# A change to a kernel

A Trainium2 kernel in Tile for eight cores. Each change is traced through the code before it is run; then its result is given, and at the end why.

## The inputs

From the reference program:

~~~python
kernel_name = 'mk_conv_attn_hybrid_d2_conv_nhwc96_acec33'
~~~

The reference program's inputs, by name, type and shape, before any split over the cores:

~~~text
x: bfloat16 [8, 64, 64, 96]
L0_conv_in_proj_w: bfloat16 [384, 96]
L0_conv_conv_w: bfloat16 [192, 1, 3, 3]
L0_conv_conv_b: bfloat16 [192]
L0_conv_x_proj_w: bfloat16 [4, 38, 192]
L0_conv_dt_proj_w: bfloat16 [4, 192, 6]
L0_conv_dt_proj_b: bfloat16 [4, 192]
L0_conv_A_logs: bfloat16 [768, 16]
L0_conv_Ds: bfloat16 [768]
L0_conv_ln_g: bfloat16 [192]
L0_conv_ln_b: bfloat16 [192]
L0_conv_out_proj_w: bfloat16 [96, 192]
L1_attn_Wqkv: bfloat16 [96, 288]
L1_attn_bqkv: bfloat16 [288]
L1_attn_Wff: bfloat16 [96, 96]
L1_attn_bff: bfloat16 [96]
L1_ffn_W1: bfloat16 [384, 96]
L1_ffn_b1: bfloat16 [384]
L1_ffn_W2: bfloat16 [96, 384]
L1_ffn_b2: bfloat16 [96]
~~~

## The kernel

This version passes the check below. Parts that the changes do not touch are left out, as marked.

~~~python
import concourse.bass as bass
from concourse import mybir
from concourse.masks import make_identity
BF = mybir.dt.bfloat16
F16 = mybir.dt.float16
F32 = mybir.dt.float32
U16 = mybir.dt.uint16
ACT = mybir.ActivationFunctionType
OP = mybir.AluOpType
AX = mybir.AxisListType
PSUM = bass.MemoryType.PSUM
DRAM = bass.MemoryType.DRAM
L = 4096
HL = 2048
D = 192
def input_shard_spec():
    return {"x": (("core_a", "core_b", "hbm"), None, None, None)}
def bc(ap, shape):
    return ap.to_broadcast(shape)
def kernel(tc, ins, outs):
    nc = tc.nc
    x_d = ins["x"][0].rearrange("h w c -> (h w) c")
    out_d = outs[0]
    from contextlib import ExitStack
    with ExitStack() as top:
        cst = top.enter_context(tc.tile_pool(name="cst", bufs=1))
        drm = top.enter_context(tc.tile_pool(name="drm", bufs=1, space=DRAM))
        main_stack = top.enter_context(ExitStack())
        identf = cst.tile([128, 128], F32, name="identf")
        make_identity(nc, identf[:])
        ident = cst.tile([128, 128], BF, name="ident")
        nc.vector.tensor_copy(ident[:], identf[:])
        sel = cst.tile([128, 16, 8, 16], BF, name="sel")
        nc.gpsimd.tensor_copy(
            sel[:], bc(ident[:].rearrange("p (g j) -> p g j", g=16).unsqueeze(3), [128, 16, 8, 16]))
        self_f = cst.tile([128, 8], F32, name="self_f")
        nc.vector.tensor_reduce(self_f[:], identf[:].rearrange("p (j n) -> p j n", n=16), axis=AX.X, op=OP.add)
        selY = cst.tile([128, 8], BF, name="selY")
        nc.vector.tensor_copy(selY[:], self_f[:])
        eighth = cst.tile([128, 128], BF, name="eighth")
        nc.vector.memset(eighth[:], 0.125)
        mhalf = cst.tile([128, 32], F32, name="mhalf")
        nc.vector.memset(mhalf[:], -0.5)
        acol = cst.tile([128, 96], F32, name="acol")
        dtb = cst.tile([128, 6], F32, name="dtb")
        wbcA = cst.tile([128, 4, 256], BF, name="wbcA")
        wbcB = cst.tile([128, 2, 256], BF, name="wbcB")
        wdA = cst.tile([128, 4, 128], BF, name="wdA")
        wdB = cst.tile([128, 2, 128], BF, name="wdB")
        wdA2 = cst.tile([128, 2, 128], BF, name="wdA2")
        wdB2 = cst.tile([128, 128], BF, name="wdB2")
        diagA = cst.tile([128, 128], BF, name="diagA")
        diagB = cst.tile([128, 64], BF, name="diagB")
        def quant(v):
            u = v.bitcast(U16)
            nc.vector.tensor_scalar(out=u, in0=u, scalar1=3221225472.0, scalar2=3221225472.0, op0=OP.add,
                                    op1=OP.subtract)
        idh = cst.tile([128, 128], F16, name="idh")
        nc.gpsimd.tensor_copy(idh[:], identf[:])
        wo1 = cst.tile([128, 96], BF, name="wo1")
        wo2 = cst.tile([64, 96], BF, name="wo2")
        lgf = cst.tile([128, 4], F32, name="lgf")
        wq = cst.tile([97, 288], BF, name="wq")
        wff = cst.tile([96, 96], BF, name="wff")
        bff = cst.tile([1, 96], BF, name="bff")
        wqTb = cst.tile([96, 97], BF, name="wqTb")
        maskb = cst.tile([96, 96], BF, name="maskb")
        w1T = cst.tile([96, 384], F16, name="w1T")
        w2T = cst.tile([128, 3, 96], F16, name="w2T")
        b1q = cst.tile([128, 3], F32, name="b1q")
        b2q = cst.tile([128, 96], F16, name="b2q")
        wzT = cst.tile([96, 192], BF, name="wzT")
        y13D = drm.tile([L, D], BF, name="y13D")
        xnD = drm.tile([96, L], BF, name="xnD")
        duD = [[drm.tile([128, L], BF, name=f"duD{p}{t}") for t in range(3)] for p in range(2)]
        big = main_stack.enter_context(tc.tile_pool(name="big", bufs=1))
        X13A = big.tile([128, 2, HL], BF, name="X13A", tag="xb0")
        X13B = big.tile([128, 2, HL], BF, name="X13B", tag="xb1")
        X02A = big.tile([128, 2, HL], BF, name="X02A")
        X02B = big.tile([128, 2, HL], BF, name="X02B")
        with tc.tile_pool(name="pro", bufs=1) as pro, tc.tile_pool(name="pps", bufs=1, space=PSUM) as pps:
            xl = pro.tile([128, 4, 8, 96], BF, name="xl")
# ... lines 83 to 85 left out
            winA = pro.tile([128, 96], BF, name="winA")
            winB = pro.tile([128, 96], BF, name="winB")
            wz1 = pro.tile([128, 96], BF, name="wz1")
            wz2 = pro.tile([64, 96], BF, name="wz2")
# ... lines 90 to 96 left out
            cwA = pro.tile([128, 9], BF, name="cwA")
            cwB = pro.tile([128, 9], BF, name="cwB")
# ... lines 99 to 102 left out
            cb16 = pro.tile([128, 2], BF, name="cb16")
# ... lines 104 to 106 left out
            cbf = pro.tile([128, 2], F32, name="cbf")
            nc.vector.tensor_copy(cbf[:], cb16[:])
            def prep_tail_weights():
                wo = pro.tile([96, D], BF, name="wo")
                nc.gpsimd.dma_start(out=wo[:], in_=ins["L0_conv_out_proj_w"][:, :])
                lgb = pro.tile([128, 4], BF, name="lgb")
# ... lines 113 to 118 left out
                for a, n, w in ((0, 128, wo1), (128, 64, wo2)):
                    p = pps.tile([128, 96], BF, name="wtp", tag="tp", bufs=2)
# ... lines 121 to 126 left out
                qtp = pps.tile([96, 97], BF, name="qtp", tag="tp", bufs=2)
                nc.tensor.transpose(qtp[:], wq[:, 0:96], ident[0:97, 0:97])
                nc.vector.tensor_copy(wqTb[:], qtp[:])
                e6 = pro.tile([6, 6, 16], F32, name="e6")
                nc.vector.tensor_copy(e6[:], bc(identf[0:6, 0:6].unsqueeze(2), [6, 6, 16]))
                mkp = pps.tile([96, 96], F32, name="mkp", tag="tp", bufs=2)
# ... lines 133 to 135 left out
                w1 = pro.tile([128, 3, 96], BF, name="w1")
                nc.gpsimd.dma_start(out=w1[:], in_=ins["L1_ffn_W1"].rearrange("(a p) c -> p a c", p=128))
                w2 = pro.tile([96, 384], BF, name="w2")
                nc.gpsimd.dma_start(out=w2[:], in_=ins["L1_ffn_W2"][:, :])
                b1 = pro.tile([128, 3], BF, name="b1")
                nc.gpsimd.dma_start(out=b1[:], in_=ins["L1_ffn_b1"].rearrange("(a p) -> p a", p=128))
                b2 = pro.tile([128, 96], BF, name="b2")
                nc.gpsimd.dma_start(out=b2[:], in_=ins["L1_ffn_b2"].rearrange("(o d) -> o d", o=1).to_broadcast([128, 96]))
                b1h = pro.tile([128, 3], F16, name="b1h")
# ... lines 145 to 149 left out
                for a in range(3):
                    p = pps.tile([96, 128], BF, name="w1p", tag="tp", bufs=2)
                    nc.tensor.transpose(p[:], w1[:, a, :], ident[:])
                    nc.vector.tensor_copy(w1T[:, 128 * a:128 * a + 128], p[:])
                    p = pps.tile([128, 96], BF, name="w2p", tag="tp", bufs=2)
# ... lines 155 to 158 left out
            xp = pro.tile([96, 66, 66], BF, name="xp")
# ... lines 160 to 162 left out
            for q in range(4):
                for jg in range(2):
                    tp = pps.tile([96, 4, 128], BF, name="tp", tag="tp", bufs=2)
                    for j in range(4):
                        nc.tensor.transpose(tp[:, j, :], xl[:, q, 4 * jg + j, :], ident[:])
                    for j in range(4):
                        eng = nc.vector.tensor_copy if j % 2 else nc.scalar.copy
                        eng(xpv[:, q, 4 * jg + j], tp[:, j, :].rearrange("c (h w) -> c h w", w=8))
            st = pro.tile([96, 8, 6], F32, name="st")
            for i in range(8):
                nc.vector.bn_stats(st[:, i, :], xp[:, 1 + 8 * i:9 + 8 * i, 1:65])
            mv = pro.tile([96, 2], F32, name="mv")
            nc.vector.bn_aggr(mv[:], st[:].rearrange("p a b -> p (a b)"))
            ms = pro.tile([96, 2], F32, name="ms")
# ... lines 177 to 179 left out
            e3 = pro.tile([32, 32, 3], F32, name="e3")
            nc.vector.tensor_copy(e3[:], bc(identf[0:32, 0:32].unsqueeze(2), [32, 32, 3]))
            gmp = pps.tile([96, 96], F32, name="gmp", tag="tp", bufs=2)
            e3f = e3[:].rearrange("p a b -> p (a b)")
            nc.tensor.matmul(gmp[:], e3f, e3f, start=True, stop=True)
            gm = pro.tile([96, 96], F32, name="gm")
            nc.vector.tensor_copy(gm[:], gmp[:])
            gsp = pps.tile([96, 2], F32, name="gsp", tag="tp", bufs=2)
            nc.tensor.matmul(gsp[:], gm[:], ms[:], start=True, stop=True)
            gs = pro.tile([96, 2], F32, name="gs")
            nc.vector.tensor_scalar(out=gs[:], in0=gsp[:], scalar1=1.0 / 3.0, scalar2=None, op0=OP.mult)
            gv = pro.tile([96, 4], F32, name="gv")
            nc.vector.tensor_tensor(out=gv[:, 0:1], in0=gs[:, 0:1], in1=gs[:, 0:1], op=OP.mult)
            nc.vector.tensor_tensor(out=gv[:, 1:2], in0=gs[:, 1:2], in1=gv[:, 0:1], op=OP.subtract)
            nc.vector.tensor_scalar(out=gv[:, 1:2], in0=gv[:, 1:2], scalar1=0.0, scalar2=None, op0=OP.max)
            nc.vector.tensor_scalar(out=gv[:, 1:2], in0=gv[:, 1:2], scalar1=1e-5, scalar2=None, op0=OP.add)
            nc.gpsimd.tensor_tensor(out=gv[:, 2:3], in0=gv[:, 1:2], in1=mhalf[0:96, 0:1], op=OP.pow)
            nc.vector.tensor_scalar(out=xp[:, 1:65, 1:65], in0=xp[:, 1:65, 1:65], scalar1=gs[:, 0:1],
                                    scalar2=gv[:, 2:3], op0=OP.subtract, op1=OP.mult)
            wt = pro.tile([96, 18, 128], BF, name="wt")
            for t, (w_, c_) in enumerate(((winA, cwA), (winB, cwB))):
                sc = pro.tile([128, 9, 96], BF, name="sc", tag="sc", bufs=2)
                nc.vector.tensor_tensor(out=sc[:], in0=bc(w_[:].unsqueeze(1), [128, 9, 96]),
                                        in1=bc(c_[:].unsqueeze(2), [128, 9, 96]), op=OP.mult)
                for q in range(3):
                    wp = pps.tile([96, 3, 128], BF, name="wp", tag="tp", bufs=2)
                    for i in range(3):
                        nc.tensor.transpose(wp[:, i, :], sc[:, 3 * q + i, :], ident[:])
                    nc.vector.tensor_copy(wt[:, 9 * t + 3 * q:9 * t + 3 * q + 3, :], wp[:])
            zp = pps.tile([96, 192], BF, name="zp", tag="tp", bufs=2)
# ... lines 210 to 212 left out
            xn = pro.tile([96, 4, 8, 128], BF, name="xn")
# ... lines 214 to 217 left out
            def prep_scalars():
                al = pro.tile([96, 128], BF, name="al")
                nc.sync.dma_start(out=al[:], in_=ins["L0_conv_A_logs"].rearrange("(q j) n -> q (j n)", j=8))
                alp = pps.tile([128, 96], BF, name="alp", tag="tp", bufs=2)
                nc.tensor.transpose(alp[:], al[:], ident[0:96, 0:96])
                nc.scalar.activation(acol[:], alp[:], ACT.Exp)
                nc.vector.tensor_scalar(out=acol[:], in0=acol[:], scalar1=-1.0, scalar2=None, op0=OP.mult)
                db = ins["L0_conv_dt_proj_b"].rearrange("k d -> d k")
                dt16 = pro.tile([128, 6], BF, name="dt16")
# ... lines 227 to 232 left out
                ds16 = pro.tile([128, 8], BF, name="ds16")
# ... lines 234 to 236 left out
                dsum = pro.tile([128, 2], F32, name="dsum")
# ... lines 238 to 240 left out
            def prep_proj():
                rbc = pro.tile([38, 2, 8, 16], BF, name="rbc")
# ... lines 243 to 245 left out
                rd = pro.tile([38, 4, 192], BF, name="rd")
                nc.gpsimd.memset(rd[:], 0.0)
                dtl = pro.tile([128, 4, 6], BF, name="dtl")
                dtl2 = pro.tile([64, 4, 6], BF, name="dtl2")
# ... lines 250 to 252 left out
                for k in range(4):
                    dp = pps.tile([6, 192], BF, name="dp", tag="tp", bufs=2)
# ... lines 255 to 257 left out
                xpw = pro.tile([38, 4, 256], BF, name="xpw")
# ... lines 259 to 262 left out
                for k in range(4):
                    ph, hi = (0, k // 2) if k % 2 == 1 else (1, k // 2)
                    for t in range(2):
                        wx = pps.tile([128, 448], F32, name="wx", tag="cv", bufs=4)
# ... lines 267 to 278 left out
            for hb in range(8):
# ... lines 280 to 284 left out
                for t, (xo, xs) in enumerate(((X02A, X13A), (X02B, X13B))):
                    cp = pps.tile([128, 512], F32, name="cp", tag="cv", bufs=4)
# ... lines 287 to 298 left out
        wk = ws.enter_context(tc.tile_pool(name="wk", bufs=1, reuse_waits="tile"))
        mps = ws.enter_context(tc.tile_pool(name="mps", bufs=1, space=PSUM, reuse_waits="tile"))
        KS = ((1, 3), (0, 2))
        state = [dict(B=[None, None], C=[None, None], D=[None] * 3, T=[None, None]) for _ in range(2)]
        XS = ((X13A, X13B), (X02A, X02B))
        SLOT = {(0, "B", 0): "B0", (0, "B", 1): "B1", (0, "C", 0): "C0", (0, "C", 1): "C1",
# ... lines 305 to 308 left out
        def flat(t):
            return t[:].rearrange("p e i -> p (e i)")
        def array(ph, kind, i):
            if state[ph][kind][i] is None:
                state[ph][kind][i] = big.tile([128, L], BF, name=f"{kind}{ph}{i}", tag=SLOT[ph, kind, i])
            return state[ph][kind][i]
        def xpart(ph):
            r = slice(64 * ph, 64 * ph + 64)
            return r, flat(XS[ph][0]), flat(XS[ph][1])
        def task_bc(ph, kind, i, e, hh, eng="act"):
            k, j = KS[ph][i], "BC".index(kind)
            r, XAf, XBf = xpart(ph)
            dst = array(ph, kind, i)
            c0 = HL * e + 1024 * hh
            rp = mps.tile([128, 1024], F32, name="rp", tag="rep", bufs=2)
            for c in range(2):
                s = slice(c0 + 512 * c, c0 + 512 * c + 512)
                o = rp[:, 512 * c:512 * c + 512]
                nc.tensor.matmul(o, wbcA[:, k, 128 * j:128 * j + 128], XAf[:, s], start=True, stop=False)
                nc.tensor.matmul(o, wbcB[r, k // 2, 128 * j:128 * j + 128], XBf[r, s], start=False, stop=True)
            if eng == "act":
                nc.scalar.copy(dst[:, c0:c0 + 1024], rp[:])
            else:
                nc.vector.tensor_copy(dst[:, c0:c0 + 1024], rp[:])
        def task_d(ph, t, e, hh, eng):
            r, XAf, XBf = xpart(ph)
            dl = array(ph, "D", t)
            if t < 2:
                k = KS[ph][t]
                w1, w2, bcol = wdA[:, k, :], wdB[r, k // 2, :], k
            else:
                w1, w2, bcol = wdA2[:, ph, :], wdB2[r, :], 4 + ph
            c0 = HL * e + 1024 * hh
            s = slice(c0, c0 + 1024)
            hold = []
            def one():
                rp = mps.tile([128, 1024], F32, name="rp", tag="rep", bufs=2)
                for c in range(2):
                    q = slice(c0 + 512 * c, c0 + 512 * c + 512)
                    o = rp[:, 512 * c:512 * c + 512]
                    nc.tensor.matmul(o, w1, XAf[:, q], start=True, stop=False)
                    nc.tensor.matmul(o, w2, XBf[r, q], start=False, stop=True)
                nc.scalar.activation(dl[:, s], rp[:], ACT.Softplus, bias=dtb[:, bcol:bcol + 1])
            def two():
                du = wk.tile([128, 1024], BF, name="dut", tag="tmp", bufs=2)
                eng.tensor_tensor(out=du[:], in0=dl[:, s], in1=(XAf if t < 2 else XBf)[:, s], op=OP.mult)
                hold.append(du)
            def three():
                nc.sync.dma_start(out=duD[ph][t][:, 2048 * hh + 1024 * e:2048 * hh + 1024 * e + 1024], in_=hold[0][:])
            return one, two, three
        def task_t(ph, which, e, c, eng):
            t = e if which == 0 else 2
            s = slice(HL * e + 512 * c, HL * e + 512 * c + 512)
            hold = []
            def one():
                tmp = wk.tile([128, 2, 512], BF, name="tt", tag="tmp", bufs=2)
                p0 = 2048 * (c // 2) + 1024 * e + 512 * (c % 2)
                nc.sync.dma_start(out=tmp[:, 0, :], in_=duD[ph][t][:, p0:p0 + 512])
                eng.tensor_tensor(out=tmp[:, 1, :], in0=state[ph]["B"][e][:, s], in1=state[ph]["C"][e][:, s], op=OP.mult)
                hold.append(tmp)
            def two():
                tmp = hold[0]
                dst = array(ph, "T", which)
                ps = mps.tile([128, 1024], F32, name="rp", tag="rep", bufs=2)
                nc.tensor.matmul(ps[:, 0:512], eighth[:], tmp[:, 1, :], start=True, stop=True)
                nc.vector.tensor_tensor(out=dst[:, s], in0=ps[:, 0:512], in1=tmp[:, 0, :], op=OP.mult)
            return one, two
        ysbs = [big.tile([128, 32, D], BF, name="ysb13", tag="ysb"), None]
# ... lines 377 to 386 left out
        N = len(halves)
        NP = N // 2
        def rep_exp(u, es, dst):
            lhs, sc, Dv, o = u["rep"]
            rp = mps.tile([128, 1024], F32, name="rp", tag="rep", bufs=2)
            for c in range(2):
                for q, e in enumerate(es):
                    nc.tensor.matmul(rp[:, 512 * c:512 * c + 512], lhs, Dv[:, e, o + 512 * c:o + 512 * c + 512],
                                     start=(q == 0), stop=(q == len(es) - 1))
            nc.scalar.activation(dst[:], rp[:], ACT.Exp, scale=sc)
        def stage_a(h):
            u = halves[h]
            ph, g, d, hh = u["ph"], u["g"], u["d"], u["hh"]
            S = state[ph]
            k = KS[ph][d]
            t = d if g < 16 else 2
            r = g if g < 16 else (g - 16) + 8 * d
            o = 1024 * hh
            du = wk.tile([128, 2, 1024], BF, name="du", tag="du", bufs=3)
            nc.sync.dma_start(out=du[:].rearrange("p e i -> p (e i)"),
                              in_=bc(duD[ph][t][8 * r:8 * r + 8, 2 * o:2 * o + 2048].unsqueeze(1), [8, 16, 2048]))
            b = wk.tile([128, 2, 1024], BF, name="b", tag="b", bufs=3)
            Bv = S["B"][d][:].rearrange("p (e i) -> p e i", e=2)
            (nc.vector if h < 2 else nc.gpsimd).tensor_tensor(out=b[:], in0=du[:], in1=Bv[:, :, o:o + 1024], op=OP.mult)
            u["rep"] = (sel[:, r].rearrange("p j n -> p (j n)"), acol[:, k * 24 + g:k * 24 + g + 1],
                        S["D"][t][:].rearrange("p (e i) -> p e i", e=2), o)
            as_ = wk.tile([128, 1024], BF, name="as_", tag="as", bufs=2)
            P = wk.tile([128, 1024], BF, name="P", tag="P", bufs=4)
            rep_exp(u, (1 - d,), as_)
            rep_exp(u, (0, 1), P)
            u.update(b=b, as_=as_, P=P)
        def stage_a2(h):
            u = halves[h]
            u["af"] = wk.tile([128, 1024], BF, name="af", tag="af", bufs=4)
            rep_exp(u, (u["d"],), u["af"])
        def stage_m2(h):
            u = halves[h]
            m2 = wk.tile([128, 1024], BF, name="m2", tag="m2", bufs=2)
            nc.vector.tensor_tensor(out=m2[:], in0=u["as_"][:], in1=u["b"][:, u["d"]], op=OP.mult)
            u["m2"] = m2
        def stage_s(h):
            u = halves[h]
            sp = mps.tile([128, 1024], F32, name="sp", tag="sp", bufs=1)
            for c in range(2):
                q = slice(512 * c, 512 * c + 512)
                nc.tensor.matmul(sp[:, q], ident[:], u["b"][:, 1 - u["d"], q], start=True, stop=False)
                nc.tensor.matmul(sp[:, q], ident[:], u["m2"][:, q], start=False, stop=True)
            u["sp"] = sp
        def stage_scan(h):
            u = halves[h]
            d, o = u["d"], 1024 * u["hh"]
            s = 1 - d
            if u["n"] == 0:
                X = wk.tile([128, 2, HL + 2], BF, name="X", tag="X", bufs=2)
                z = 0 if d == 0 else HL
                nc.vector.memset(X[:, s, z:z + 1], 0.0)
            else:
                X = halves[h - 1]["X"]
            u["X"] = X
            P, sp = u["P"], u["sp"]
            xo = X[:, s, 1 - d + o:1 - d + o + 1024]
            if d == 0:
                init = 0.0 if u["n"] == 0 else X[:, s, o:o + 1]
                nc.vector.tensor_tensor_scan(xo, P[:], sp[:], init, OP.mult, OP.add)
            else:
                init = 0.0 if u["n"] == 0 else X[:, s, o + 1024:o + 1025]
                nc.vector.tensor_tensor_scan(xo[:, ::-1], P[:, ::-1], sp[:, ::-1], init, OP.mult, OP.add)
        cur = {}
        def stage_c(h):
            u = halves[h]
            d, X, o, off = u["d"], u["X"], 1024 * u["hh"], 1 - u["d"]
            f, s = d, 1 - d
            nc.vector.tensor_tensor(out=X[:, f, off + o:off + o + 1024], in0=u["af"][:],
                                    in1=X[:, s, 1 - off + o:1 - off + o + 1024], op=OP.mult)
            hC = wk.tile([128, 2, 1024], BF, name="hC", tag="hC", bufs=2)
            Cv = state[u["ph"]]["C"][d][:].rearrange("p (e i) -> p e i", e=2)
            nc.vector.tensor_tensor(out=hC[:], in0=X[:, :, off + o:off + o + 1024], in1=Cv[:, :, o:o + 1024], op=OP.mult)
            u["hC"] = hC
        def rows(o, q, r):
            a = o + 512 * q + r
            return slice(a, a + 509, 4)
        def stage_y(h):
            u = halves[h]
            ph, g, d, hh, hC = u["ph"], u["g"], u["d"], u["hh"], u["hC"]
            S = state[ph]
            gi = g % 2
            if gi == 0 and d == 0 and u["n"] == 0:
                cur["yps"] = mps.tile([128, 2, 32, 8], F32, name="yps", tag="yps", bufs=2)
# ... lines 475 to 488 left out
            T = S["T"]
# ... lines 490 to 506 left out
            if last:
# ... lines 508 to 512 left out
                if ph == 1 and g == 1:
                    ysbs[1] = big.tile([128, 32, D], BF, name="ysb02", tag="ysb")
# ... lines 515 to 518 left out
        def load_y13(i, q):
            if q == 0:
                y13h[i] = big.tile([128, 16, D], BF, name=f"y13h{i}", tag=("C1", "Dl2")[i])
            yv = y13D[:].rearrange("(w j q h) d -> w q h j d", w=8, j=8, q=4)
            for w in range(8):
                nc.sync.dma_start(out=y13h[i][w:w + 121:8, 8 * q:8 * q + 8, :], in_=yv[w, 2 * i + q])
        def task_z(q):
            hold = []
            def one():
                if q == 0:
                    zT[0] = big.tile([128, L], BF, name="zTA", tag="Dl0")
                    zT[1] = big.tile([64, L], BF, name="zTB", tag="Dl1")
                xc = wk.tile([96, 1024], BF, name="xc", tag="tmp", bufs=2)
                nc.sync.dma_start(out=xc[:], in_=xnD[:, 1024 * q:1024 * q + 1024])
                hold.append(xc)
            def two():
                for zt, a, n in ((zT[0], 0, 128), (zT[1], 128, 64)):
                    rp = mps.tile([128, 1024], F32, name="rp", tag="rep", bufs=2)
                    for c in range(2):
                        nc.tensor.matmul(rp[0:n, 512 * c:512 * c + 512], wzT[:, a:a + n],
                                         hold[0][:, 512 * c:512 * c + 512], start=True, stop=True)
                    nc.scalar.activation(zt[:, 1024 * q:1024 * q + 1024], rp[0:n, :], ACT.Silu)
            return one, two
        def load_x():
            late["x"] = big.tile([128, 4, 768], BF, name="xres", tag="B0")
            nc.sync.dma_start(out=late["x"][:], in_=x_d.rearrange("(q p j) c -> p q (j c)", q=4, p=128))
        plan = {}
        def at(h, *fns):
            plan.setdefault(h, []).extend(fns)
        def pt(fn, *a):
            return lambda: fn(*a)
        def staged(h, gaps, fns):
            for fn, gap in zip(fns, gaps):
                plan.setdefault(h + gap, []).insert(0, fn) if gap else at(h, fn)
        order = ((0, 0), (1, 0), (0, 1), (1, 1))
        rorder = ((0, 1), (1, 1), (0, 0), (1, 0))
        pool, dve = nc.gpsimd, nc.vector
        for e, hh in order[:2]:
            for fn in task_d(0, 0, e, hh, dve):
                fn()
        for e, hh in order[:2]:
            task_bc(0, "B", 0, e, hh, "dve")
        for e, hh in order[2:]:
            at(-3, *task_d(0, 0, e, hh, dve))
        for e, hh in order[2:]:
            at(-3, pt(task_bc, 0, "B", 0, e, hh, "dve"))
        for e, hh in order[:2]:
            at(-2, pt(task_bc, 0, "C", 0, e, hh, "dve"))
        for e, hh in order[2:]:
            at(-1, pt(task_bc, 0, "C", 0, e, hh, "dve"))
        for i, (e, hh) in enumerate(rorder):
            h0 = -1 + i // 2
            at(h0, *task_d(0, 1, e, hh, dve))
            at(h0, pt(task_bc, 0, "B", 1, e, hh, "dve" if i < 2 else "act"))
            at(2 + i // 2, pt(task_bc, 0, "C", 1, e, hh))
            staged(1 + i, (0, 1), task_t(0, 0, 0, i, dve))
            staged(5 + i // 2, (0, 1), task_t(0, 0, 1, i, dve))
        for i, (e, hh) in enumerate(order):
            staged(12 + 3 * i, (0, 1, 2), task_d(0, 2, e, hh, pool))
        for i in range(8):
            staged(26 + i, (0, 2), task_t(0, 1, i // 4, i % 4, pool))
        for i, (e, hh) in enumerate(order):
            at(38 + 4 * i, pt(task_bc, 1, "B", 0, e, hh))
            at(40 + 4 * i, pt(task_bc, 1, "B", 1, e, hh))
            staged(65 + 3 * i, (0, 1, 2), task_d(1, 0, e, hh, pool))
            at(66 + 3 * i, pt(task_bc, 1, "C", 0, e, hh))
            staged(77 + 3 * i, (0, 1, 2), task_d(1, 1, *rorder[i], pool))
            at(NP - 3 + i, pt(task_bc, 1, "C", 1, *rorder[i]))
            staged(NP - 5 + i, (0, 2), task_t(1, 0, 0, i, pool))
            staged(NP + 2 + i, (0, 2), task_t(1, 0, 1, i, pool))
            at(NP + 1 + i, pt(load_y13, i // 2, i % 2))
            staged(NP + 12 + 3 * i, (0, 1, 2), task_d(1, 2, e, hh, pool))
            staged(NP + 68 + 4 * i, (0, 2), task_z(i))
        for i in range(8):
            staged(NP + 26 + 2 * i, (0, 2), task_t(1, 1, i // 4, i % 4, pool))
        at(NP + 67, load_x)
        ET = mybir.EngineType
        with tc.manual_schedule(engines={ET.PE, ET.Activation, ET.DVE, ET.Pool, ET.SP}):
            for h in range(-3, N + 1):
                if 0 <= h < N:
                    stage_scan(h)
                if h + 3 < N:
# ... lines 601 to 613 left out
        assert not plan
        ws.close()
        tl = top.enter_context(tc.tile_pool(name="tl", bufs=1, reuse_waits="tile"))
        tps = top.enter_context(tc.tile_pool(name="tps", bufs=1, space=PSUM, reuse_waits="tile"))
        J = 32
        y = ysbs[1]
        zTA, zTB, xres = zT[0], zT[1], late["x"]
        wqf = tl.tile([97, 288], F32, name="wqf")
        nc.gpsimd.tensor_copy(wqf[:], wq[:])
        wfff = tl.tile([96, 96], F32, name="wfff")
        nc.gpsimd.tensor_copy(wfff[:], wff[:])
        bfff = tl.tile([1, 96], F32, name="bfff")
        nc.gpsimd.tensor_copy(bfff[:], bff[:])
        wqT = tl.tile([96, 97], F32, name="wqT")
        nc.gpsimd.tensor_copy(wqT[:], wqTb[:])
        elast = tl.tile([1, 97], F32, name="elast")
        nc.gpsimd.memset(elast[:, 0:96], 0.0)
        nc.gpsimd.memset(elast[:, 96:97], 1.0)
        yn = tl.tile([128, J, D], BF, name="yn")
        t1h = [big.tile([128, 16, 96], F32, name=f"t1{i}", tag=("Dl2", "B1")[i]) for i in range(2)]
        def t1(j, n=4):
            return t1h[j // 16][:, j % 16:j % 16 + n, :]
        ygA = big.tile([128, J, 128], BF, name="ygA", tag="C0")
        ygB = big.tile([64, J, 128], BF, name="ygB", tag="C1")
        tn = big.tile([128, J, 98], F16, name="tn", tag="xb0")
        nc.gpsimd.memset(tn[:, :, 96:98], 1.0)
        tnT = big.tile([97, J, 128], F16, name="tnT", tag="xb1")
        x2 = big.tile([128, J, 96], F16, name="x2", tag="X02A")
        xqT = big.tile([96, J, 128], F16, name="xqT", tag="X02B")
        res = big.tile([128, 4, 768], BF, name="res", tag="T0")
        every = [tl.tile([128, 8, 768], BF, name=f"every{q}") for q in range(4)]
        class Norm:
            def __init__(self, nm, n, eps):
                self.n, self.eps = n, eps
                self.st = tl.tile([128, J, 6], F32, name=nm + "st", tag="lnst", bufs=2)
                self.mu, self.rs, self.nb, self.df = (tl.tile([128, J], F32, name=nm + s, tag="ln" + s, bufs=2)
                                                      for s in ("mu", "rs", "nb", "df"))
            def stats(self, src, q):
                st = self.st
                for j in range(8 * q, 8 * q + 8):
                    nc.vector.bn_stats(st[:, j, :], src(j))
                s = slice(8 * q, 8 * q + 8)
                mu, rs, nb, df = self.mu[:, s], self.rs[:, s], self.nb[:, s], self.df[:, s]
                nc.vector.tensor_tensor(out=df, in0=st[:, s, 1], in1=st[:, s, 4], op=OP.subtract)
                nc.vector.tensor_tensor(out=rs, in0=st[:, s, 2], in1=st[:, s, 5], op=OP.add)
                nc.vector.tensor_tensor(out=df, in0=df, in1=df, op=OP.mult)
                nc.vector.scalar_tensor_tensor(out=rs, in0=rs, scalar=4.0 / self.n, in1=df, op0=OP.mult, op1=OP.add)
                nc.vector.tensor_scalar(out=rs, in0=rs, scalar1=0.25, scalar2=self.eps, op0=OP.mult, op1=OP.add)
                nc.scalar.activation(rs, rs, ACT.Sqrt)
                nc.vector.tensor_tensor(out=mu, in0=st[:, s, 1], in1=st[:, s, 4], op=OP.add)
                nc.vector.tensor_scalar(out=mu, in0=mu, scalar1=0.5, scalar2=None, op0=OP.mult)
            def bias(self, q):
                s = slice(8 * q, 8 * q + 8)
                nc.vector.reciprocal(self.rs[:, s], self.rs[:, s])
                nc.vector.scalar_tensor_tensor(out=self.nb[:, s], in0=self.mu[:, s], scalar=-1.0, in1=self.rs[:, s],
                                               op0=OP.mult, op1=OP.mult)
            def apply(self, dst, src, j, act):
                if act:
                    nc.scalar.activation(dst, src, ACT.Identity, scale=self.rs[:, j:j + 1], bias=self.nb[:, j:j + 1])
                else:
                    nc.vector.tensor_scalar(out=dst, in0=src, scalar1=self.mu[:, j:j + 1], scalar2=self.rs[:, j:j + 1],
                                            op0=OP.subtract, op1=OP.mult)
        n0 = Norm("n0", 192.0, 1e-5)
        n1 = Norm("n1", 96.0, 1e-5)
        def gate(q):
            n0.bias(q)
            for j in range(8 * q, 8 * q + 8):
                n0.apply(yn[:, j, :], y[:, j, :], j, j % 2)
            for j4 in range(8 * q, 8 * q + 8, 4):
                pA = tps.tile([128, 4, 128], BF, name="pA", tag="tr", bufs=2)
                pB = tps.tile([64, 4, 128], BF, name="pB", tag="tr2", bufs=2)
                for j in range(4):
                    nc.tensor.transpose(pA[:, j, :], yn[:, j4 + j, 0:128], ident[:])
                    nc.tensor.transpose(pB[:, j, :], yn[:, j4 + j, 128:192], ident[:])
                s = slice(128 * j4, 128 * j4 + 512)
                for yg, p, zt, n, c in ((ygA, pA, zTA, 128, 0), (ygB, pB, zTB, 64, 1)):
                    v = yg[:, j4:j4 + 4, :].rearrange("p j l -> p (j l)")
                    nc.scalar.activation(v, p[:].rearrange("p j l -> p (j l)"), ACT.Identity, scale=lgf[0:n, c:c + 1],
                                         bias=lgf[0:n, 2 + c:3 + c])
                    nc.vector.tensor_tensor(out=v, in0=v, in1=zt[:, s], op=OP.mult)
                po = tps.tile([128, 4, 96], F32, name="po", tag="po", bufs=2)
                nc.tensor.matmul(po[:].rearrange("p j c -> p (j c)"), ident[:],
                                 xres[:, q, 96 * (j4 % 8):96 * (j4 % 8) + 384], start=True, stop=False,
                                 skip_group_check=True)
                for j in range(4):
                    nc.tensor.matmul(po[:, j, :], ygA[:, j4 + j, :], wo1[:], start=False, stop=False, skip_group_check=True)
                    nc.tensor.matmul(po[:, j, :], ygB[:, j4 + j, :], wo2[:], start=False, stop=j == 3,
                                     skip_group_check=True)
                nc.scalar.copy(t1(j4), po[:])
        gps = tps.tile([97, 97], F32, name="gps", tag="gps")
        def gram(q):
            n1.bias(q)
            for j in range(8 * q, 8 * q + 8):
                n1.apply(tn[:, j, 0:96], t1h[j // 16][:, j % 16, :], j, j % 2)
            for j4 in range(8 * q, 8 * q + 8, 4):
                pA = tps.tile([97, 4, 128], F16, name="pA2", tag="tr", bufs=2)
                for j in range(4):
                    nc.tensor.transpose(pA[:, j, :], tn[:, j4 + j, 0:97], idh[:])
                    nc.tensor.matmul(gps[:], tn[:, j4 + j, 0:97], tn[:, j4 + j, 0:97], start=(j4 + j == 0),
                                     stop=(j4 + j == J - 1))
                nc.scalar.copy(tnT[:, j4:j4 + 4, :], pA[:])
# ... lines 715 to 724 left out
        hqs = [big.tile([128, 3, 512], F16, name=f"hq{i}", tag=("T1", "B0")[i]) for i in range(2)]
        G = tl.tile([97, 97], F32, name="G")
        nc.vector.tensor_copy(G[:], gps[:])
        def small(lhsT, rhs, m, n, nm, mul=None, extra=None):
            p = tps.tile([m, n], F32, name=nm + "p", tag="po", bufs=2)
            nc.tensor.matmul(p[:], lhsT, rhs, start=True, stop=extra is None)
            if extra is not None:
                nc.tensor.matmul(p[:], extra[0], extra[1], start=False, stop=True)
            o = tl.tile([m, n], F32, name=nm)
            if mul is None:
                nc.vector.tensor_copy(o[:], p[:])
            else:
                nc.vector.tensor_tensor(out=o[:], in0=p[:], in1=mul, op=OP.mult)
            return o
        T2 = small(G[:], wqf[:, 96:192], 97, 96, "T2")
        KVT = small(wqf[:, 192:288], T2[:], 96, 96, "KVT", mul=maskb[:])
        M1 = small(KVT[:], wfff[:], 96, 96, "M1")
        Mf = small(wqT[:], M1[:], 97, 96, "Mf", extra=(elast[:], bfff[:]))
        M = tl.tile([97, 96], BF, name="M")
        Ml = tl.tile([97, 96], BF, name="Ml")
# ... lines 745 to 747 left out
        def attend(q):
            for j4 in range(8 * q, 8 * q + 8, 4):
                po = tps.tile([128, 4, 96], F32, name="po2", tag="po", bufs=2)
                for j in range(4):
                    nc.tensor.matmul(po[:, j, :], tnT[:, j4 + j, :], M[:], start=True, stop=False)
                    nc.tensor.matmul(po[:, j, :], tnT[:, j4 + j, :], Ml[:], start=False, stop=True)
                nc.vector.tensor_tensor(out=t1(j4), in0=po[:], in1=t1(j4), op=OP.add)
            n2.stats(t_of, q)
        def ffn(q):
            n2.bias(q)
            for j in range(8 * q, 8 * q + 8):
                n2.apply(x2[:, j, :], t1h[j // 16][:, j % 16, :], j, j % 2)
            quant(x2[:, 8 * q:8 * q + 8, :])
            for j4 in range(8 * q, 8 * q + 8, 4):
                pA = tps.tile([96, 4, 128], F16, name="pA3", tag="tr", bufs=2)
                for j in range(4):
                    nc.tensor.transpose(pA[:, j, :], x2[:, j4 + j, :], idh[:])
                nc.scalar.copy(xqT[:, j4:j4 + 4, :], pA[:])
                hq = hqs[j4 // 4 % 2]
                for a in range(3):
                    hp = tps.tile([128, 512], F32, name="hp", tag="tr2", bufs=2)
                    nc.tensor.matmul(hp[:], w1T[:, 128 * a:128 * a + 128],
                                     xqT[:, j4:j4 + 4, :].rearrange("p j l -> p (j l)"), start=True, stop=True)
                    nc.scalar.copy(hq[:, a, :], hp[:])
                    nc.vector.tensor_scalar(out=hq[:, a, :], in0=hq[:, a, :], scalar1=b1q[:, a:a + 1], scalar2=0.0,
                                            op0=OP.add, op1=OP.max)
                quant(hq[:])
                po = tps.tile([128, 4, 96], F32, name="po3", tag="po", bufs=2)
                for j in range(4):
                    for a in range(3):
                        nc.tensor.matmul(po[:, j, :], hq[:, a, 128 * j:128 * j + 128], w2T[:, a, :],
                                         start=(a == 0), stop=(a == 2))
                yh = tl.tile([128, 4, 96], F16, name="yh", tag="yh", bufs=2)
                nc.scalar.copy(yh[:], po[:])
                nc.gpsimd.tensor_tensor(out=yh[:], in0=yh[:], in1=bc(b2q[:].unsqueeze(1), [128, 4, 96]), op=OP.add)
                nc.vector.tensor_tensor(
                    out=res[:, q, 96 * (j4 % 8):96 * (j4 % 8) + 384].rearrange("p (j c) -> p j c", j=4),
                    in0=t1(j4), in1=yh[:], op=OP.add)
# ... lines 786 to 800 left out
~~~

## The check

Each version is built for the chip and then run in the instruction-level simulator with its race detector on. The run must end, and the outputs must be finite and agree with the reference within bounds. A version can fail by a data race, a semaphore race, a deadlock, NaN or inf, wrong values, a read of memory that it has not written, or a refusal by the build. The simulator fills memory that was never written with NaN and refuses most reads of bytes that still belong to an earlier tile. Tile gives a tile its slot at its first write; tiles of one tag take their slots in the order in which the code first writes them, while other ready work may be reordered; a deadlock over slots is found when the kernel is built. The race detector takes semaphore waits and drains, with what follows from them, as order. Queue order serves between TensorE's matmuls and transposes, except in the row-tile case below; on another engine it does not order a compute instruction's write after an earlier compute instruction's read, whatever the distance. It also counts as data races, when nothing orders them, two engines on one PSUM bank and 32-partition quadrant, reads included; two matmuls from different row tiles of one tiling mode into one bank and quadrant; and two Pool instructions in which different Q7 cores both read or both write the same 16 partitions, the cores being counted from each operand's start partition. A wait on an engine's compute instruction covers its earlier compute instructions. Most reads of SBUF or PSUM bytes last written under another tensor's name are refused, padding included.

## Change 1, to the kernel above

~~~diff
--- before.py
+++ after.py
@@ -42,6 +42,7 @@
         mhalf = cst.tile([128, 32], F32, name="mhalf")
         nc.vector.memset(mhalf[:], -0.5)
         acol = cst.tile([128, 96], F32, name="acol")
+        alog = cst.tile([128, 96], BF, name="alog")
         dtb = cst.tile([128, 6], F32, name="dtb")
         wbcA = cst.tile([128, 4, 256], BF, name="wbcA")
         wbcB = cst.tile([128, 2, 256], BF, name="wbcB")
@@ -79,6 +80,12 @@
         X02A = big.tile([128, 2, HL], BF, name="X02A")
         X02B = big.tile([128, 2, HL], BF, name="X02B")
         with tc.tile_pool(name="pro", bufs=1) as pro, tc.tile_pool(name="pps", bufs=1, space=PSUM) as pps:
+            wzero = pro.tile([128, 512], BF, name="wzero")
+            nc.vector.memset(wzero[:], 0.0)
+            def warm(n):
+                wp_ = pps.tile([128, 512], F32, name="warm", tag="cv", bufs=4)
+                for _ in range(n):
+                    nc.tensor.matmul(wp_[:], wzero[:, 0:128], wzero[:], start=True, stop=True)
             xl = pro.tile([128, 4, 8, 96], BF, name="xl")
             xv = x_d.rearrange("(q p j) c -> p q j c", q=4, p=128)
             for q in range(4):
@@ -156,6 +163,17 @@
                     nc.vector.tensor_copy(w2T[:, a, :], p[:])
                 quant(w1T[:])
                 quant(w2T[:])
+            warm(10)
+            wt = pro.tile([96, 18, 128], BF, name="wt")
+            for t, (w_, c_) in enumerate(((winA, cwA), (winB, cwB))):
+                sc = pro.tile([128, 9, 96], BF, name="sc", tag="sc", bufs=2)
+                nc.vector.tensor_tensor(out=sc[:], in0=bc(w_[:].unsqueeze(1), [128, 9, 96]),
+                                        in1=bc(c_[:].unsqueeze(2), [128, 9, 96]), op=OP.mult)
+                for q in range(3):
+                    wp = pps.tile([96, 3, 128], BF, name="wp", tag="tp", bufs=2)
+                    for i in range(3):
+                        nc.tensor.transpose(wp[:, i, :], sc[:, 3 * q + i, :], ident[:])
+                    nc.vector.tensor_copy(wt[:, 9 * t + 3 * q:9 * t + 3 * q + 3, :], wp[:])
             xp = pro.tile([96, 66, 66], BF, name="xp")
             nc.vector.memset(xp[:, 0:66:65, :], 0.0)
             nc.vector.memset(xp[:, 1:65, 0:66:65], 0.0)
@@ -165,9 +183,8 @@
                     tp = pps.tile([96, 4, 128], BF, name="tp", tag="tp", bufs=2)
                     for j in range(4):
                         nc.tensor.transpose(tp[:, j, :], xl[:, q, 4 * jg + j, :], ident[:])
-                    for j in range(4):
-                        eng = nc.vector.tensor_copy if j % 2 else nc.scalar.copy
-                        eng(xpv[:, q, 4 * jg + j], tp[:, j, :].rearrange("c (h w) -> c h w", w=8))
+                    nc.scalar.copy(xpv[:, q, 4 * jg:4 * jg + 4], tp[:].rearrange("c j (h w) -> c j h w", w=8))
+            warm(8)
             st = pro.tile([96, 8, 6], F32, name="st")
             for i in range(8):
                 nc.vector.bn_stats(st[:, i, :], xp[:, 1 + 8 * i:9 + 8 * i, 1:65])
@@ -188,6 +205,7 @@
             nc.tensor.matmul(gsp[:], gm[:], ms[:], start=True, stop=True)
             gs = pro.tile([96, 2], F32, name="gs")
             nc.vector.tensor_scalar(out=gs[:], in0=gsp[:], scalar1=1.0 / 3.0, scalar2=None, op0=OP.mult)
+            warm(8)
             gv = pro.tile([96, 4], F32, name="gv")
             nc.vector.tensor_tensor(out=gv[:, 0:1], in0=gs[:, 0:1], in1=gs[:, 0:1], op=OP.mult)
             nc.vector.tensor_tensor(out=gv[:, 1:2], in0=gs[:, 1:2], in1=gv[:, 0:1], op=OP.subtract)
@@ -196,16 +214,6 @@
             nc.gpsimd.tensor_tensor(out=gv[:, 2:3], in0=gv[:, 1:2], in1=mhalf[0:96, 0:1], op=OP.pow)
             nc.vector.tensor_scalar(out=xp[:, 1:65, 1:65], in0=xp[:, 1:65, 1:65], scalar1=gs[:, 0:1],
                                     scalar2=gv[:, 2:3], op0=OP.subtract, op1=OP.mult)
-            wt = pro.tile([96, 18, 128], BF, name="wt")
-            for t, (w_, c_) in enumerate(((winA, cwA), (winB, cwB))):
-                sc = pro.tile([128, 9, 96], BF, name="sc", tag="sc", bufs=2)
-                nc.vector.tensor_tensor(out=sc[:], in0=bc(w_[:].unsqueeze(1), [128, 9, 96]),
-                                        in1=bc(c_[:].unsqueeze(2), [128, 9, 96]), op=OP.mult)
-                for q in range(3):
-                    wp = pps.tile([96, 3, 128], BF, name="wp", tag="tp", bufs=2)
-                    for i in range(3):
-                        nc.tensor.transpose(wp[:, i, :], sc[:, 3 * q + i, :], ident[:])
-                    nc.vector.tensor_copy(wt[:, 9 * t + 3 * q:9 * t + 3 * q + 3, :], wp[:])
             zp = pps.tile([96, 192], BF, name="zp", tag="tp", bufs=2)
             nc.tensor.transpose(zp[:, 0:128], wz1[:], ident[:])
             nc.tensor.transpose(zp[:, 128:192], wz2[:], ident[0:64, 0:64])
@@ -220,8 +228,7 @@
                 nc.sync.dma_start(out=al[:], in_=ins["L0_conv_A_logs"].rearrange("(q j) n -> q (j n)", j=8))
                 alp = pps.tile([128, 96], BF, name="alp", tag="tp", bufs=2)
                 nc.tensor.transpose(alp[:], al[:], ident[0:96, 0:96])
-                nc.scalar.activation(acol[:], alp[:], ACT.Exp)
-                nc.vector.tensor_scalar(out=acol[:], in0=acol[:], scalar1=-1.0, scalar2=None, op0=OP.mult)
+                nc.vector.tensor_copy(alog[:], alp[:])
                 db = ins["L0_conv_dt_proj_b"].rearrange("k d -> d k")
                 dt16 = pro.tile([128, 6], BF, name="dt16")
                 nc.sync.dma_start(out=dt16[:, 0:4], in_=db[0:128, :])
@@ -298,6 +305,9 @@
         ws = top.enter_context(ExitStack())
         wk = ws.enter_context(tc.tile_pool(name="wk", bufs=1, reuse_waits="tile"))
         mps = ws.enter_context(tc.tile_pool(name="mps", bufs=1, space=PSUM, reuse_waits="tile"))
+        def prep_a():
+            nc.scalar.activation(acol[:], alog[:], ACT.Exp)
+            nc.vector.tensor_scalar(out=acol[:], in0=acol[:], scalar1=-1.0, scalar2=None, op0=OP.mult)
         KS = ((1, 3), (0, 2))
         state = [dict(B=[None, None], C=[None, None], D=[None] * 3, T=[None, None]) for _ in range(2)]
         XS = ((X13A, X13B), (X02A, X02B))
@@ -371,8 +381,12 @@
                 dst = array(ph, "T", which)
                 ps = mps.tile([128, 1024], F32, name="rp", tag="rep", bufs=2)
                 nc.tensor.matmul(ps[:, 0:512], eighth[:], tmp[:, 1, :], start=True, stop=True)
+                hold.extend((dst, ps))
+            def three():
+                tmp, dst, ps = hold
                 nc.vector.tensor_tensor(out=dst[:, s], in0=ps[:, 0:512], in1=tmp[:, 0, :], op=OP.mult)
-            return one, two
+            three.early = True
+            return one, two, three
         ysbs = [big.tile([128, 32, D], BF, name="ysb13", tag="ysb"), None]
         y13h = [None, None]
         zT = [None, None]
@@ -407,16 +421,16 @@
                               in_=bc(duD[ph][t][8 * r:8 * r + 8, 2 * o:2 * o + 2048].unsqueeze(1), [8, 16, 2048]))
             b = wk.tile([128, 2, 1024], BF, name="b", tag="b", bufs=3)
             Bv = S["B"][d][:].rearrange("p (e i) -> p e i", e=2)
-            (nc.vector if h < 2 else nc.gpsimd).tensor_tensor(out=b[:], in0=du[:], in1=Bv[:, :, o:o + 1024], op=OP.mult)
+            (nc.vector if h < 3 else nc.gpsimd).tensor_tensor(out=b[:], in0=du[:], in1=Bv[:, :, o:o + 1024], op=OP.mult)
             u["rep"] = (sel[:, r].rearrange("p j n -> p (j n)"), acol[:, k * 24 + g:k * 24 + g + 1],
                         S["D"][t][:].rearrange("p (e i) -> p e i", e=2), o)
             as_ = wk.tile([128, 1024], BF, name="as_", tag="as", bufs=2)
-            P = wk.tile([128, 1024], BF, name="P", tag="P", bufs=4)
             rep_exp(u, (1 - d,), as_)
-            rep_exp(u, (0, 1), P)
-            u.update(b=b, as_=as_, P=P)
+            u.update(b=b, as_=as_)
         def stage_a2(h):
             u = halves[h]
+            u["P"] = wk.tile([128, 1024], BF, name="P", tag="P", bufs=4)
+            rep_exp(u, (0, 1), u["P"])
             u["af"] = wk.tile([128, 1024], BF, name="af", tag="af", bufs=4)
             rep_exp(u, (u["d"],), u["af"])
         def stage_m2(h):
@@ -543,60 +557,69 @@
             late["x"] = big.tile([128, 4, 768], BF, name="xres", tag="B0")
             nc.sync.dma_start(out=late["x"][:], in_=x_d.rearrange("(q p j) c -> p q (j c)", q=4, p=128))
         plan = {}
+        early = {}
         def at(h, *fns):
             plan.setdefault(h, []).extend(fns)
         def pt(fn, *a):
             return lambda: fn(*a)
         def staged(h, gaps, fns):
             for fn, gap in zip(fns, gaps):
-                plan.setdefault(h + gap, []).insert(0, fn) if gap else at(h, fn)
+                if hasattr(fn, "early"):
+                    early.setdefault(h + gap, []).append(fn)
+                elif gap and h > 8:
+                    plan.setdefault(h + gap, []).insert(0, fn)
+                else:
+                    at(h, fn)
         order = ((0, 0), (1, 0), (0, 1), (1, 1))
         rorder = ((0, 1), (1, 1), (0, 0), (1, 0))
         pool, dve = nc.gpsimd, nc.vector
+        def now(fns):
+            for fn in fns:
+                fn()
         for e, hh in order[:2]:
-            for fn in task_d(0, 0, e, hh, dve):
-                fn()
+            now(task_d(0, 0, e, hh, dve))
         for e, hh in order[:2]:
             task_bc(0, "B", 0, e, hh, "dve")
         for e, hh in order[2:]:
-            at(-3, *task_d(0, 0, e, hh, dve))
+            now(task_d(0, 0, e, hh, dve))
+        for e, hh in rorder:
+            now(task_d(0, 1, e, hh, dve))
         for e, hh in order[2:]:
-            at(-3, pt(task_bc, 0, "B", 0, e, hh, "dve"))
-        for e, hh in order[:2]:
-            at(-2, pt(task_bc, 0, "C", 0, e, hh, "dve"))
-        for e, hh in order[2:]:
-            at(-1, pt(task_bc, 0, "C", 0, e, hh, "dve"))
+            task_bc(0, "B", 0, e, hh, "dve")
+        prep_a()
+        for i, (e, hh) in enumerate(order):
+            at(-3 + i // 2, pt(task_bc, 0, "C", 0, e, hh, "dve"))
         for i, (e, hh) in enumerate(rorder):
-            h0 = -1 + i // 2
-            at(h0, *task_d(0, 1, e, hh, dve))
-            at(h0, pt(task_bc, 0, "B", 1, e, hh, "dve" if i < 2 else "act"))
+            at(-1 + i // 2, pt(task_bc, 0, "B", 1, e, hh, "dve" if i < 2 else "act"))
             at(2 + i // 2, pt(task_bc, 0, "C", 1, e, hh))
-            staged(1 + i, (0, 1), task_t(0, 0, 0, i, dve))
-            staged(5 + i // 2, (0, 1), task_t(0, 0, 1, i, dve))
+            staged(1 + i, (0, 0, 1), task_t(0, 0, 0, i, dve))
+            staged(5 + i // 2, (0, 0, 1), task_t(0, 0, 1, i, dve))
         for i, (e, hh) in enumerate(order):
             staged(12 + 3 * i, (0, 1, 2), task_d(0, 2, e, hh, pool))
         for i in range(8):
-            staged(26 + i, (0, 2), task_t(0, 1, i // 4, i % 4, pool))
+            staged(26 + 2 * i, (0, 1, 2), task_t(0, 1, i // 4, i % 4, pool))
         for i, (e, hh) in enumerate(order):
-            at(38 + 4 * i, pt(task_bc, 1, "B", 0, e, hh))
-            at(40 + 4 * i, pt(task_bc, 1, "B", 1, e, hh))
+            at(44 + 4 * i, pt(task_bc, 1, "B", 0, e, hh))
+            at(46 + 4 * i, pt(task_bc, 1, "B", 1, e, hh))
             staged(65 + 3 * i, (0, 1, 2), task_d(1, 0, e, hh, pool))
             at(66 + 3 * i, pt(task_bc, 1, "C", 0, e, hh))
             staged(77 + 3 * i, (0, 1, 2), task_d(1, 1, *rorder[i], pool))
             at(NP - 3 + i, pt(task_bc, 1, "C", 1, *rorder[i]))
-            staged(NP - 5 + i, (0, 2), task_t(1, 0, 0, i, pool))
-            staged(NP + 2 + i, (0, 2), task_t(1, 0, 1, i, pool))
+            staged(NP - 5 + i, (0, 1, 2), task_t(1, 0, 0, i, pool))
+            staged(NP + 1 + i, (0, 1, 2), task_t(1, 0, 1, i, pool))
             at(NP + 1 + i, pt(load_y13, i // 2, i % 2))
             staged(NP + 12 + 3 * i, (0, 1, 2), task_d(1, 2, e, hh, pool))
             staged(NP + 68 + 4 * i, (0, 2), task_z(i))
         for i in range(8):
-            staged(NP + 26 + 2 * i, (0, 2), task_t(1, 1, i // 4, i % 4, pool))
+            staged(NP + 26 + 2 * i, (0, 1, 2), task_t(1, 1, i // 4, i % 4, pool))
         at(NP + 67, load_x)
         ET = mybir.EngineType
         with tc.manual_schedule(engines={ET.PE, ET.Activation, ET.DVE, ET.Pool, ET.SP}):
             for h in range(-3, N + 1):
                 if 0 <= h < N:
                     stage_scan(h)
+                for fn in early.pop(h, ()):
+                    fn()
                 if h + 3 < N:
                     stage_a(h + 3)
                 if 0 <= h + 1 < N:
@@ -611,7 +634,7 @@
                     fn()
                 if 0 <= h + 2 < N:
                     stage_m2(h + 2)
-        assert not plan
+        assert not plan and not early
         ws.close()
         tl = top.enter_context(tc.tile_pool(name="tl", bufs=1, reuse_waits="tile"))
         tps = top.enter_context(tc.tile_pool(name="tps", bufs=1, space=PSUM, reuse_waits="tile"))
@@ -642,6 +665,10 @@
         xqT = big.tile([96, J, 128], F16, name="xqT", tag="X02B")
         res = big.tile([128, 4, 768], BF, name="res", tag="T0")
         every = [tl.tile([128, 8, 768], BF, name=f"every{q}") for q in range(4)]
+        def warm(n):
+            p = tps.tile([128, 512], F32, name="warm", tag="warm")
+            for _ in range(n):
+                nc.tensor.matmul(p[:], ident[:], zTA[:, 0:512], start=True, stop=True)
         class Norm:
             def __init__(self, nm, n, eps):
                 self.n, self.eps = n, eps
@@ -676,6 +703,7 @@
         n0 = Norm("n0", 192.0, 1e-5)
         n1 = Norm("n1", 96.0, 1e-5)
         def gate(q):
+            warm(8 if q == 0 else 3)
             n0.bias(q)
             for j in range(8 * q, 8 * q + 8):
                 n0.apply(yn[:, j, :], y[:, j, :], j, j % 2)
@@ -702,6 +730,7 @@
                 nc.scalar.copy(t1(j4), po[:])
         gps = tps.tile([97, 97], F32, name="gps", tag="gps")
         def gram(q):
+            warm(3)
             n1.bias(q)
             for j in range(8 * q, 8 * q + 8):
                 n1.apply(tn[:, j, 0:96], t1h[j // 16][:, j % 16, :], j, j % 2)
@@ -754,6 +783,7 @@
                 nc.vector.tensor_tensor(out=t1(j4), in0=po[:], in1=t1(j4), op=OP.add)
             n2.stats(t_of, q)
         def ffn(q):
+            warm(3)
             n2.bias(q)
             for j in range(8 * q, 8 * q + 8):
                 n2.apply(x2[:, j, :], t1h[j // 16][:, j % 16, :], j, j % 2)
@@ -769,8 +799,11 @@
                     nc.tensor.matmul(hp[:], w1T[:, 128 * a:128 * a + 128],
                                      xqT[:, j4:j4 + 4, :].rearrange("p j l -> p (j l)"), start=True, stop=True)
                     nc.scalar.copy(hq[:, a, :], hp[:])
-                    nc.vector.tensor_scalar(out=hq[:, a, :], in0=hq[:, a, :], scalar1=b1q[:, a:a + 1], scalar2=0.0,
-                                            op0=OP.add, op1=OP.max)
+                    if a == 1:
+                        nc.scalar.activation(hq[:, a, :], hq[:, a, :], ACT.Relu, bias=b1q[:, a:a + 1])
+                    else:
+                        nc.vector.tensor_scalar(out=hq[:, a, :], in0=hq[:, a, :], scalar1=b1q[:, a:a + 1], scalar2=0.0,
+                                                op0=OP.add, op1=OP.max)
                 quant(hq[:])
                 po = tps.tile([128, 4, 96], F32, name="po3", tag="po", bufs=2)
                 for j in range(4):
@@ -780,7 +813,7 @@
                 yh = tl.tile([128, 4, 96], F16, name="yh", tag="yh", bufs=2)
                 nc.scalar.copy(yh[:], po[:])
                 nc.gpsimd.tensor_tensor(out=yh[:], in0=yh[:], in1=bc(b2q[:].unsqueeze(1), [128, 4, 96]), op=OP.add)
-                nc.vector.tensor_tensor(
+                nc.gpsimd.tensor_tensor(
                     out=res[:, q, 96 * (j4 % 8):96 * (j4 % 8) + 384].rearrange("p (j c) -> p j c", j=4),
                     in0=t1(j4), in1=yh[:], op=OP.add)
         ov = out_d.rearrange("r h w c -> r (h w) c").rearrange("r (q p j) c -> q p r (j c)", q=4, p=128)
~~~

### Trace

1. Hunks in order.
 - `cst` gains `alog` [128,96] BF.
 - `pro` gains `wzero` and `warm(n)`, which writes PSUM tag "cv" (bufs=4).
 - The `wt`/`sc`/`wp` block moves ahead of `xp`, after `warm(10)`.
 - Eight copies per `q` into `xpv` become two ACT copies. `warm(8)` appears twice.
 - `prep_scalars` writes `alog`; a new `prep_a` makes `acol`.
 - `task_t` gains `three`, flagged `early`.
 - `b` goes to DVE for h<3. `P` moves from `stage_a` to `stage_a2`.
 - `staged`, the plan numbers and the prologue order change, and an `early` dict is popped after `stage_scan`.
 - Tail: PSUM tag "warm" reading `zTA`, calls in `gate`, `gram` and `ffn`, one Relu on ACT, and the `res` add on Pool.

2. SBUF space, in bytes per partition, for the scan phase.
 - `cst` tiles as printed, before: 512+256+4096+32+16+256+128+384+24+2048+1024+1024+512+512+256+256+128+256+192+192+16+576+192+192+194+192+768+576+12+192+384 = 15398.
 - `wk`: tmp 4096, du 12288, b 12288, as 4096, P 8192, af 8192, m2 4096, X 16400, hC 8192 = 77840.
 - `big`: thirteen 8192-byte tags visible by name (xb0, xb1, X02A, X02B, B0, B1, C0, C1, Dl0, Dl1, Dl2, T0, T1) = 106496, plus ysb 12288.
 - Sum 212022, about 212160 with padding to 32. `alog` adds 192, giving 212352 against about 208 KiB. The Trainium skill gives that figure only as approximate.
 - About 500 bytes remain. Left-out lines of `stage_y` could hold small `wk` tiles, so this is tight but no overrun is shown.
 - `wzero` (1024) sits in `pro`, which closes before `wk`.

3. PSUM in the prologue: "tp" 2 banks and "cv" 4 banks. `warm` writes [128,512] F32, exactly one bank, so no growth. Every warm matmul has `start=True, stop=True`, nobody reads it, and `wzero` is memset first. Could a warm tile hold a "cv" slot for ever? Its only accessors are those matmuls, which depend only on the memset.

4. Moved `wt` block. It reads `winA`, `cwA`, `winB`, `cwB` and `ident`. Those tiles are declared above; their loads are partly left out but precede this point, with no consumer between that could rewrite them. The "tp" order changes, yet each `wp` is evacuated by the `tensor_copy` right after it and waits on nothing later. No cycle.

5. ACT copy: destination `xpv[:, q, 4*jg:4*jg+4]`, source `tp` viewed as [96,4,16,8]. The earlier per-j copy placed `tp[:, j, :]` viewed `(h w)`, w=8, at `xpv[:, q, 4*jg+j]`; the slice stacks four of these. That is three free dims plus the partition, within the four-dim operand layout. ScalarE may read PSUM in bf16. The values are the same.

6. `acol`. `alp` is BF, so `alog` holds identical bits and Exp gives the same result. `prep_a()` is called after the prologue tasks and before the schedule; the first read of `acol` is the `scale` in `rep_exp`, at h=-3. `prep_scalars` is partly left out, but its write of `alog` is printed. The same function makes `dtb`, which `task_d` needs before `prep_a`.

7. Prologue arrays. D(0,0), D(0,1) and all of B(0,0) are now written before the loop; C(0,0) is planned at -3 and -2 instead of -2 and -1. Each is earlier than it was. B(0,1) remains at -1 and 0. Each `task_d` tmp is produced and stored at once, so two "tmp" slots suffice.

8. `P` in `stage_a2`. `stage_scan(h)` reads `u["P"]`. Does `stage_a2(h)` run earlier? The call line is left out. With four `af` slots, a lead over `stage_scan` is plausible, but no printed line proves it. `u["rep"]` is set in `stage_a`. The D slot's last reader was already the `af` call in `stage_a2`, so D lifetimes do not lengthen.

9. `task_t` values. `hold` is [tmp] after `one` and [tmp, dst, ps] after `two`; `three` unpacks three. Every caller supplies three gaps. `task_z` keeps two gaps for two functions. For h ≤ 8 `staged` uses `at(h, fn)`, and there the gaps before `three` are all 0.

10. Slots in the first trips.
 - plan[3] = [C copy, one, two, C copy]: `ps` holds one "rep" slot, and the last C copy takes the other and frees it.
 - plan[5] = [one0, two0, one1, two1]: both "rep" slots and both "tmp" slots stay held. Does anything ask for either before release? After the plan comes only `stage_m2(7)`, then `stage_scan(6)`, then early[6] with both `three` calls, and only then `stage_a(9)`. No request falls between.
 - On the engines, `stage_scan(6)` needs inputs placed ahead of plan[5]'s `two`, or `stage_s` work that holds no "rep" slot. The cycle does not form.

11. Middle trips. Stride 2 at 26+2i: `one` at 26, `two` at 27, `three` early at 28, before the next `one` in plan[28]. The last is at 40, 41, 42. B(1,0) starts at 44. T[1] comes from t=2, whose halves have g ≥ 16 and so come much later.

12. Last trips. At NP-5+i the stride is 1: during plan[H], `two(i-1)` runs first, then `one(i)`; two tmps are live, and `three(i-1)` frees one in early[H+1]. At NP-3 a C copy uses the second "rep" slot. The second set starts at NP+1, after the first set's last `three` at NP. C(1,1) part (1,0), which NP+1 needs, is written at NP. The T writes for phase 1 are no later than before. Early keys end at NP+42, so `not early` holds.

13. Tail PSUM: tr 2, tr2 2, po 2, gps 1, warm 1 = 8 banks, each tile at most 2 KiB. Exactly full and legal, unless a left-out line adds a tag.

14. Tail `warm` reads `zTA[:, 0:512]`, BF against BF `ident`, written by Silu from `task_z(0)`. It now lives until `ffn`. Is Dl0 claimed by a later tile? The printed tail tags are Dl2, B1, C0, C1, xb0, xb1, X02A, X02B, T0, T1 and B0; Dl0 is absent.

15. Relu on ACT: bias `b1q` is F32 [128,1], the input is the same F16 `hq`, and max(x+b,0) is the same function. The in-place access is a tracked dependency. `quant(hq[:])` follows on DVE.

16. Pool add: `t1` F32, `yh` F16 and `res` BF, all in SBUF, as Pool requires. All start at partition 0, so the same cores serve the same partitions. The shared SBUF port costs time only.

17. Weighing. The riskiest new access is the delayed read `in0=ps[:, 0:512]` with both "rep" slots held at h=5; `for fn in early.pop(h, ()): fn()` standing before `stage_a` closes it. The residues are the unseen place of `stage_a2`, a narrow SBUF margin and full PSUM, none of which shows a failure. The forecast is a pass.

Verdict before the run: it passes the check (chance of passing: 77 in 100).

### Result

The version passed the check.

## Why change 1 passed

A near version deadlocked:

~~~text
concourse.bass_interp.DeadlockException: Deadlock detected!
Tile tt_1305 (needed by I-1306, InstDMACopy from kernel.py::376) is waiting for a slot of tag 'tmp' of pool 'wk' (bufs=2); all of that tag's slots are held by tt_1248, tt_1302.
Tile sp_1323 (needed by I-1324, InstMatmult from kernel.py::446) is waiting for a slot of tag 'sp' (without tag= or offset=, a tile's tag is its name) of pool 'mps' (bufs=1); all of that tag's slots are held by sp_1264.
Tile as__1318 (needed by I-1322, InstActivation from kernel.py::410) is waiting for a slot of tag 'as' of pool 'wk' (bufs=2); all of that tag's slots are held by as__1205, as__1259.
[cut]
~~~

From that version to this one:

~~~diff
--- before.py
+++ after.py
@@ -567,5 +567,5 @@
                 if hasattr(fn, "early"):
                     early.setdefault(h + gap, []).append(fn)
-                elif gap:
+                elif gap and h > 8:
                     plan.setdefault(h + gap, []).insert(0, fn)
                 else:
@@ -593,10 +593,10 @@
             at(-1 + i // 2, pt(task_bc, 0, "B", 1, e, hh, "dve" if i < 2 else "act"))
             at(2 + i // 2, pt(task_bc, 0, "C", 1, e, hh))
-            staged(1 + i, (0, 1, 2), task_t(0, 0, 0, i, dve))
-            staged(5 + i // 2, (0, 1, 2), task_t(0, 0, 1, i, dve))
+            staged(1 + i, (0, 0, 1), task_t(0, 0, 0, i, dve))
+            staged(5 + i // 2, (0, 0, 1), task_t(0, 0, 1, i, dve))
         for i, (e, hh) in enumerate(order):
             staged(12 + 3 * i, (0, 1, 2), task_d(0, 2, e, hh, pool))
         for i in range(8):
-            staged(26 + 2 * i, (0, 2, 3), task_t(0, 1, i // 4, i % 4, pool))
+            staged(26 + 2 * i, (0, 1, 2), task_t(0, 1, i // 4, i % 4, pool))
         for i, (e, hh) in enumerate(order):
             at(44 + 4 * i, pt(task_bc, 1, "B", 0, e, hh))
@@ -606,11 +606,11 @@
             staged(77 + 3 * i, (0, 1, 2), task_d(1, 1, *rorder[i], pool))
             at(NP - 3 + i, pt(task_bc, 1, "C", 1, *rorder[i]))
-            staged(NP - 5 + i, (0, 2, 3), task_t(1, 0, 0, i, pool))
-            staged(NP + 1 + i, (0, 2, 3), task_t(1, 0, 1, i, pool))
+            staged(NP - 5 + i, (0, 1, 2), task_t(1, 0, 0, i, pool))
+            staged(NP + 1 + i, (0, 1, 2), task_t(1, 0, 1, i, pool))
             at(NP + 1 + i, pt(load_y13, i // 2, i % 2))
             staged(NP + 12 + 3 * i, (0, 1, 2), task_d(1, 2, e, hh, pool))
             staged(NP + 68 + 4 * i, (0, 2), task_z(i))
         for i in range(8):
-            staged(NP + 26 + 2 * i, (0, 2, 3), task_t(1, 1, i // 4, i % 4, pool))
+            staged(NP + 26 + 2 * i, (0, 1, 2), task_t(1, 1, i // 4, i % 4, pool))
         at(NP + 67, load_x)
         ET = mybir.EngineType
~~~

The place that failed is `plan[5]`, where, as again in `plan[6]`, two `tt` tiles are allocated and tag "tmp" has `bufs=2`. The line that keeps it right is `staged(1 + i, (0, 0, 1), ...)`. The fourth `task_t` of the first set then runs `one` and `two` in `plan[4]`, and its `three` in `early[5]`. That frees its tile before `plan[5]` runs `one, two, one, two`, and `early[6]` frees both new tiles before `stage_a(9)` and before `plan[6]` allocates two more, since `staged(5 + i // 2, (0, 0, 1), ...)` puts their `three` calls there.

In the near version gaps `(0, 1, 2)` made `plan[5]` run `two` of the fourth task, then two `one`s, while that task's `three` waited for `early[6]`. Three tiles were needed in two slots. The message fits: `tt_1305` waits while `tt_1248` and `tt_1302` hold the slots; likely these are the second set's second, the first set's fourth, and the second set's first.

The freeing multiply is a DVE instruction queued behind the `tensor_tensor` that needs `tt_1305`, so it never runs. The waits on `sp` and `as_` follow, since their readers `stage_scan` and `stage_m2` are also on DVE.

The deciding rule comes from code and message: a slot's release must not stand, on an in-order engine, behind a request that exceeds `bufs` without it. Before the change, `two` itself did the multiply, first in `plan[5]`.

On a chip. No chip run of this version is shown, and a pass in the simulator leaves that open.

The trace in hindsight. The forecast was right. Step 10 decided it: at `plan[5]` it counted both "tmp" and both "rep" slots held, and found no request before `early[6]`. It did not say that the fourth task's tile is released in `early[5]`, which is what the near version lacked, and step 17 credits only the `early.pop` loop, which by its place frees the later pair. Recounted: 15398, 77840, 106496 and 212022 bytes, the 8 tail banks, and keys up to NP+42 all hold. Steps 5, 6 and 8 rested on left-out lines (the `xpv` view, `dtb`, the place of `stage_a2`), and step 10 on a guess about `stage_s`. The pass settles for the simulator the doubts on space, banks and the `P` order.

To carry over. When a task's last read is split off and delayed under a manual schedule, list for each step where two task series meet which tiles of the tag are still held, and check that every release is queued ahead of the request that exceeds `bufs`.
